# A change to a kernel

A Trainium2 kernel in Tile for eight cores. Each change is traced through the code before it is run; then its result is given, and at the end why.

## The inputs

From the reference program:

~~~python
kernel_name = 'mk_xattn_seq_d2_seqx_r2_c9be3d'
~~~

The reference program's inputs, by name, type and shape, before any split over the cores:

~~~text
x: bfloat16 [8, 100, 512]
ctx_1024: bfloat16 [8, 722, 512]
L0_xattn_wq: bfloat16 [512, 512]
L0_xattn_bq: bfloat16 [512]
L0_xattn_wk: bfloat16 [512, 512]
L0_xattn_bk: bfloat16 [512]
L0_xattn_wv: bfloat16 [512, 512]
L0_xattn_bv: bfloat16 [512]
L0_xattn_wo: bfloat16 [512, 512]
L0_xattn_bo: bfloat16 [512]
L0_xattn_ln1_g: bfloat16 [512]
L0_xattn_ln1_b: bfloat16 [512]
L0_xattn_ln2_g: bfloat16 [512]
L0_xattn_ln2_b: bfloat16 [512]
L0_xattn_w1: bfloat16 [512, 2048]
L0_xattn_b1: bfloat16 [2048]
L0_xattn_w2: bfloat16 [2048, 512]
L0_xattn_b2: bfloat16 [512]
L1_xattn_Wq: bfloat16 [512, 1024]
L1_xattn_Wk: bfloat16 [512, 1024]
L1_xattn_Wv: bfloat16 [512, 1024]
L1_xattn_Wfc: bfloat16 [1024, 512]
L1_xattn_gamma: bfloat16 [512]
L1_xattn_beta: bfloat16 [512]
~~~

## The kernel

This version passes the check below.

~~~python
from concourse import mybir
from concourse.libnrt import PhysicalAddress, get_dma_mask_from_physical, logical_to_physical_core_id
BF = mybir.dt.bfloat16
F32 = mybir.dt.float32
ACT = mybir.ActivationFunctionType
OP = mybir.AluOpType
AX = mybir.AxisListType
ENG = mybir.EngineType
SQ, SK, E = 100, 722, 512
SKP = 768
KT = 6
KN = [128] * 5 + [82]
TABLE = "natural_log_exp_and_others"
def input_shard_spec():
    b = ("core_a", "core_b", "hbm")
    return {"x": (b, None, None), "ctx_1024": (b, None, None)}
def kernel(tc, ins, outs):
    nc = tc.nc
    from contextlib import ExitStack
    from itertools import chain
    with ExitStack() as es:
        cst = es.enter_context(tc.sbuf_pool(name="cst", bufs=1))
        wk_ = es.enter_context(tc.sbuf_pool(name="work", bufs=3))
        pools = {}
        def psum(wide, narrow):
            if pools:
                pools["stack"].close()
            st = pools["stack"] = es.enter_context(ExitStack())
            pools["p1"] = st.enter_context(tc.psum_pool(name=f"p{wide}{len(names)}", bufs=wide, reuse_waits="tile"))
            pools["s"] = st.enter_context(tc.psum_pool(name=f"s{wide}{len(names)}", bufs=narrow, reuse_waits="tile"))
            names.append(wide)
        names = []
        es.enter_context(tc.manual_schedule(engines={ENG.PE, ENG.Activation, ENG.DVE, ENG.SP}))
        psum(2, 4)
        def T(shape, dt, name):
            return cst.tile(shape, dt, name=name)
        def P1T():
            return pools["p1"].tile([128, 2, 512], F32, name="p1")
        def S(shape=(128, 512), dt=F32):
            return pools["s"].tile(list(shape), dt, name="s")
        craw = T([128, KT, E], BF, "craw")
        xs = T([128, E], BF, "xs")
        ctx = ins["ctx_1024"]
        nc.sync.dma_start(out=craw[:, 0, :], in_=ctx[0, 0:128, :])
        nc.scalar.dma_start(out=craw[:, 1, :], in_=ctx[0, 128:256, :])
        nc.scalar.dma_start(out=craw[:, 2, :], in_=ctx[0, 256:384, :])
        nc.scalar.dma_start(out=craw[:, 3:5, :], in_=ctx[0, 384:640, :].rearrange("(t p) d -> p t d", p=128))
        def wtile(key, kt, n):
            return T([128, kt, n], BF, "w_" + key), ins[key][:, :].rearrange("(k p) n -> p k n", p=128)
        wk, wk_d = wtile("L0_xattn_wk", 4, 512)
        wq, wq_d = wtile("L0_xattn_wq", 4, 512)
        wv, wv_d = wtile("L0_xattn_wv", 4, 512)
        wo, wo_d = wtile("L0_xattn_wo", 4, 512)
        w1, w1_d = wtile("L0_xattn_w1", 4, 2048)
        w2, w2_d = wtile("L0_xattn_w2", 16, 512)
        Wk = [T([128, 4, 512], BF, f"Wk{i}") for i in range(2)]
        Wk_d = ins["L1_xattn_Wk"][:, :].rearrange("(k p) n -> p k n", p=128)
        Wq, Wq_d = wtile("L1_xattn_Wq", 4, 1024)
        Wv, Wv_d = wtile("L1_xattn_Wv", 4, 1024)
        Wf, Wf_d = wtile("L1_xattn_Wfc", 8, 512)
        for i in range(2):
            nc.sync.dma_start(out=Wv[:, 2 * i : 2 * i + 2, 0:512], in_=Wv_d[:, 2 * i : 2 * i + 2, 0:512])
        nc.sync.dma_start(out=craw[:82, 5, :], in_=ctx[0, 640:722, :])
        nc.sync.dma_start(out=xs[:SQ, :], in_=ins["x"][0, :, :])
        nc.sync.dma_start(out=Wk[0][:], in_=Wk_d[:, :, 0:512])
        nc.sync.dma_start(out=wk[:], in_=wk_d)
        nc.sync.dma_start(out=wq[:], in_=wq_d)
        nc.sync.dma_start(out=wv[:], in_=wv_d)
        nc.sync.dma_start(out=Wk[1][:], in_=Wk_d[:, :, 512:1024])
        nc.sync.dma_start(out=Wv[:, :, 512:1024], in_=Wv_d[:, :, 512:1024])
        nc.sync.dma_start(out=wo[:], in_=wo_d)
        for i in range(4):
            nc.sync.dma_start(out=w1[:, :, 512 * i : 512 * i + 512], in_=w1_d[:, :, 512 * i : 512 * i + 512])
        prmA = T([8, 128], BF, "prmA")
        prmC = T([12, 128], BF, "prmC")
        prmB = T([24, 128], BF, "prmB")
        for i, nme in enumerate(["ln1_g", "ln1_b"]):
            nc.scalar.dma_start(out=prmA[4 * i : 4 * i + 4, :], in_=ins["L0_xattn_" + nme][:].rearrange("(a b) -> a b", b=128))
        nc.scalar.preload_act_table_set(TABLE)
        ident = T([128, 128], BF, "ident")
        nc.gpsimd.memset(ident[:], 0.0)
        nc.gpsimd.affine_select(
            out=ident[:], in_=ident[:], compare_op=OP.not_equal, fill=1.0, base=0, pattern=[[-1, 128]], channel_multiplier=1
        )
        ones = T([1, 128], BF, "ones")
        nc.gpsimd.memset(ones[:], 1.0)
        eps_t = {}
        for e in (1e-5, 1e-6):
            t = T([128, 1], F32, "eps%d" % len(eps_t))
            nc.gpsimd.memset(t[:], e)
            eps_t[e] = t
        mv = T([128, KT + 1, 2], F32, "mv")
        nc.gpsimd.memset(mv[:], 1.0)
        for i, nme in enumerate(["bk", "bq", "bv"]):
            nc.gpsimd.dma_start(out=prmC[4 * i : 4 * i + 4, :], in_=ins["L0_xattn_" + nme][:].rearrange("(a b) -> a b", b=128))
        def bload(key):
            t = T([128, E], BF, "b_" + key)
            nc.gpsimd.dma_start(out=t[:], in_=ins[key][:].partition_broadcast(128))
            return t
        for i, (nme, r0, nr) in enumerate([("ln2_g", 0, 4), ("ln2_b", 4, 4), ("b1", 8, 16)]):
            nc.gpsimd.dma_start(out=prmB[r0 : r0 + nr, :], in_=ins["L0_xattn_" + nme][:].rearrange("(a b) -> a b", b=128))
        K0T = T([128, 4, SKP], BF, "K0T")
        QP = 112
        Q0T = T([128, 4, QP], BF, "Q0T")
        V0 = T([128, KT, 16, 33], BF, "V0")
        K1T = T([128, 8, SKP], BF, "K1T")
        V1 = T([128, KT, 16, 65], BF, "V1")
        Q1T = T([128, 8, SQ], BF, "Q1T")
        nc.gpsimd.memset(Q0T[:, :, SQ:QP], 0.0)
        nc.gpsimd.memset(K1T[:, :, SK:SKP], 0.0)
        nc.gpsimd.memset(V0[:, :, :, 32:33], 1.0)
        nc.gpsimd.memset(V1[:, :, :, 64:65], 1.0)
        sel1 = T([128, 128], BF, "sel1")
        nc.gpsimd.memset(sel1[:], 0.0)
        for r in range(2):
            nc.gpsimd.memset(sel1[64 * r : 64 * r + 1, :], 1.0)
        NM = 4
        ms = []
        for i in range(NM):
            m = T([128, 128], BF, f"m{i}")
            nc.gpsimd.memset(m[:], 0.0)
            ms.append(m)
        NP = 4
        pTs = []
        for i in range(NP):
            p = T([128, 2, KT, 128], BF, f"pT{i}")
            nc.gpsimd.memset(p[:, :, :, SQ:128], 0.0)
            pTs.append(p)
        xps = []
        for i in range(3):
            t = T([QP, 2, SKP], BF, f"xp{i}")
            nc.gpsimd.memset(t[:, :, SK:SKP], 0.0)
            xps.append(t)
        rows = T([1, 2, E], BF, "rows")
        nc.gpsimd.dma_start(out=rows[:, 0, :], in_=ins["L0_xattn_bo"][:].unsqueeze(0))
        b2B = bload("L0_xattn_b2")
        gaB = bload("L1_xattn_gamma")
        beB = bload("L1_xattn_beta")
        def rstd_of(out, var, eps):
            nc.scalar.activation(out, var, ACT.Ln, bias=eps_t[eps][: var.shape[0], :])
            nc.scalar.activation(out, out, ACT.Exp, scale=-0.5)
        every = T([128, 8, E], BF, "every")
        nc.gpsimd.memset(every[:SQ], 0.0)
        st = T([128, KT + 1, 6], F32, "st")
        rs = T([128, KT + 1, 1], F32, "rs")
        cn = T([128, KT, E], BF, "cn")
        xn = T([128, E], BF, "xn")
        cT = T([128, 4, SK], BF, "cT")
        nT = T([128, 4, SK], BF, "nT")
        def ln_stats(i, src, n):
            nc.vector.bn_stats(st[:n, i, :], src)
            nc.vector.bn_aggr(mv[:n, i, :], st[:n, i, :])
        def ln_apply(i, dst, src, n):
            nc.vector.tensor_scalar(dst, src, mv[:n, i, 0:1], rs[:n, i, :], OP.subtract, OP.mult)
        HK = [(0, 384), (384, 338)]
        def raw_tr(t):
            n = KN[t]
            ps = S((128, 4, 128), BF)
            for d in range(4):
                nc.tensor.transpose(ps[:, d, :n], craw[:n, t, d * 128 : (d + 1) * 128], ident[:n, :n])
            (nc.vector.tensor_copy if t < 2 else nc.scalar.copy)(cT[:, :, t * 128 : t * 128 + n], ps[:, :, :n])
        def ln_tr(hf, d, eng):
            k0, kw = HK[hf]
            ps = S((128, 384), BF)
            for t in range(3 * hf, 3 * hf + 3):
                n = KN[t]
                nc.tensor.transpose(
                    ps[:, t * 128 - k0 : t * 128 - k0 + n], cn[:n, t, d * 128 : (d + 1) * 128], ident[:n, :n]
                )
            if eng == 0:
                nc.vector.tensor_scalar(nT[:, d, k0 : k0 + kw], ps[:, :kw], G1[:, d : d + 1], B1[:, d : d + 1], OP.mult, OP.add)
            else:
                nc.scalar.activation(
                    nT[:, d, k0 : k0 + kw], ps[:, :kw], ACT.Identity, bias=B1[:, d : d + 1], scale=G1[:, d : d + 1]
                )
        def transp4(dst, src, scale=None, bias=None):
            ps = S((128, 4, 128), BF)
            for d in range(4):
                nc.tensor.transpose(ps[:, d, :SQ], src[:SQ, d * 128 : (d + 1) * 128], ident[:SQ, :SQ])
            if scale is None:
                nc.vector.tensor_copy(dst[:], ps[:, :, :SQ])
            else:
                for d in range(4):
                    nc.vector.tensor_scalar(
                        dst[:, d, :], ps[:, d, :SQ], scale[:, d : d + 1], bias[:, d : d + 1], OP.mult, OP.add
                    )
        def kproj(ps, j, w, src, hf):
            for d in range(4):
                yield nc.tensor.matmul(
                    ps, w[:, d, j * 128 : (j + 1) * 128], src[:, d, hf * 361 : hf * 361 + 361], start=d == 0, stop=d == 3
                )
        def vproj(ps, t, w, src, c0):
            for d in range(4):
                yield nc.tensor.matmul(
                    ps, src[:, d, t * 128 : t * 128 + KN[t]], w[:, d, c0 : c0 + 512], start=d == 0, stop=d == 3
                )
        def run(g):
            for _ in g:
                pass
        def k1_full(j):
            ps = P1T()
            for hf in range(2):
                run(kproj(ps[:, hf, :361], j % 4, Wk[j // 4], cT, hf))
            nc.scalar.copy(K1T[:, j, 0:SK].rearrange("p (h k) -> p h k", h=2), ps[:, :, :361])
        def bank(wide):
            if wide is None:
                return S()
            return P1T()[:, 0, :] if wide is True else wide
        onv = [False]
        def evac(dst, src):
            (nc.vector.tensor_copy if onv[0] else nc.scalar.copy)(dst, src)
        def k1_half(j, hf, wide=None):
            ps = bank(wide)
            yield from kproj(ps[:, :361], j % 4, Wk[j // 4], cT, hf)
            evac(K1T[:, j, hf * 361 : hf * 361 + 361], ps[:, :361])
        def k0_half(j, hf, wide=None):
            ps = bank(wide)
            yield from kproj(ps[:, :361], j, wk, nT, hf)
            if onv[0]:
                nc.vector.tensor_scalar(
                    K0T[:, j, hf * 361 : hf * 361 + 361], ps[:, :361], BK[:, j : j + 1], None, OP.add
                )
            else:
                nc.scalar.activation(
                    K0T[:, j, hf * 361 : hf * 361 + 361], ps[:, :361], ACT.Identity, bias=BK[:, j : j + 1]
                )
        def v1_half(t, hf, wide=None):
            n = KN[t]
            ps = bank(wide)
            yield from vproj(ps[:n, :], t, Wv, cT, hf * 512)
            evac(V1[:n, t, hf * 8 : hf * 8 + 8, 0:64], ps[:n, :].rearrange("p (h e) -> p h e", e=64))
        def v0_one(t, _, wide=None):
            n = KN[t]
            ps = bank(wide)
            yield from vproj(ps[:n, :], t, wv, nT, 0)
            evac(V0[:n, t, :, 0:32], ps[:n, :].rearrange("p (h e) -> p h e", e=32))
        def q_proj(dst, w, src, g, bias, n=4):
            ps = S((128, 4, 128), F32)
            for j in range(n):
                for d in range(4):
                    nc.tensor.matmul(
                        ps[:, j, :SQ], w[:, d, (g + j) * 128 : (g + j + 1) * 128], src[:, d, :], start=d == 0, stop=d == 3
                    )
            if bias is None:
                nc.scalar.copy(dst[:, g : g + n, :], ps[:, :n, :SQ])
            else:
                nc.vector.scalar_tensor_tensor(
                    dst[:, g : g + 4, :SQ],
                    ps[:, :, :SQ],
                    SC0,
                    bias.unsqueeze(2).to_broadcast([128, 4, SQ]),
                    OP.mult,
                    OP.add,
                )
        fill = []
        def unit(wide=None):
            f, a, b = fill.pop(0)
            return f(a, b, wide)
        def filler(k=1, on=False):
            onv[0] = on
            for _ in range(k):
                if fill:
                    run(unit())
            onv[0] = False
        warm = T([128, 512], BF, "warm")
        nc.vector.memset(warm[:], 0.0)
        wps = S()
        for i in range(5):
            nc.tensor.matmul(wps[:], warm[:, 0:128], warm[:])
        raw_tr(0)
        raw_tr(1)
        for t in range(5):
            ln_stats(t, craw[:, t, :], 128)
        run(v1_half(0, 0))
        raw_tr(2)
        run(v1_half(1, 0))
        raw_tr(3)
        raw_tr(4)
        run(v1_half(2, 0))
        raw_tr(5)
        rstd_of(rs[:, 0:3, 0], mv[:, 0:3, 1], 1e-5)
        run(v1_half(3, 0))
        ln_stats(5, craw[:82, 5, :], 82)
        ln_stats(6, xs[:SQ, :], SQ)
        for t in range(3):
            ln_apply(t, cn[:, t, :], craw[:, t, :], 128)
        pA_ps = S((128, 8), BF)
        nc.tensor.transpose(pA_ps[:, :8], prmA[:8, :], ident[:8, :8])
        PA = T([128, 8], F32, "PA")
        nc.vector.tensor_copy(PA[:], pA_ps[:, :8])
        G1, B1 = PA[:, 0:4], PA[:, 4:8]
        rstd_of(rs[:, 3:7, 0], mv[:, 3:7, 1], 1e-5)
        for t in range(3, 6):
            ln_apply(t, cn[: KN[t], t, :], craw[: KN[t], t, :], KN[t])
        ln_apply(6, xn[:SQ, :], xs[:SQ, :], SQ)
        run(v1_half(4, 0))
        for d in range(4):
            ln_tr(0, d, d % 2)
        run(v1_half(5, 0))
        k1_full(0)
        for d in range(4):
            ln_tr(1, d, d % 2)
        pC_ps = S((128, 12), BF)
        nc.tensor.transpose(pC_ps[:, :12], prmC[:12, :], ident[:12, :12])
        PC = T([128, 12], F32, "PC")
        nc.vector.tensor_copy(PC[:], pC_ps[:, :12])
        BK, BQ, BV = [PC[:, 4 * i : 4 * i + 4] for i in range(3)]
        SC0 = 1.0 / 32**0.5
        nc.vector.tensor_scalar(BQ, BQ, SC0, None, OP.mult)
        xnT = T([128, 4, SQ], BF, "xnT")
        transp4(xnT, xn, G1, B1)
        k1_full(1)
        run(k0_half(0, 0))
        run(k0_half(0, 1))
        q_proj(Q0T, wq, xnT, 0, BQ)
        run(k1_half(2, 0))
        OT0 = T([128, 4, SQ], BF, "OT0")
        neg1 = T([128, 2], F32, "neg1")
        nc.gpsimd.memset(neg1[:], -1.0)
        class Attn:
            def __init__(self, L):
                self.L = L
                self.QT, self.KT_, self.V, self.OT = (Q0T, K0T, V0, OT0) if L == 0 else (Q1T, K1T, V1, None)
                self.dh = 32 if L == 0 else 64
                self.R = 4 if L == 0 else 2
                self.sel = None if L == 0 else sel1
                self.scale = 1.0 / 32**0.5 if L == 0 else 1.0 / 8.0
                self.copy = nc.scalar.copy if L else nc.vector.tensor_copy
                self.mT = {}
                self.oq = None
                self.ready = None
                self.OTs = {}
                self.done = []
                self.n = 0
            def loc(self, p, k):
                h = 2 * p + k
                return h // self.R, (h % self.R) * self.dh
            def p1(self, p, k):
                j, a = self.loc(p, k)
                m = ms[p % NM]
                tl = P1T()
                for hf in range(2):
                    yield nc.tensor.matmul(
                        tl[:SQ, hf, :361],
                        self.QT[a : a + self.dh, j, :],
                        self.KT_[a : a + self.dh, j, hf * 361 : hf * 361 + 361],
                    )
                nc.vector.tensor_reduce(m[:SQ, a : a + 1], tl[:SQ, :, :361], AX.XY, OP.max, negate=True)
            def mt(self, p, ps):
                m = ms[p % NM]
                nc.tensor.transpose(ps[:, :SQ], m[:SQ, :], ident[:SQ, :SQ])
            def mt_copy(self, p, ps):
                mT = wk_.tile([128, SQ], BF, name="mT")
                self.copy(mT[:], ps[:, :SQ])
                self.mT[p] = mT
            def mtfin(self, p, upto=8, copy=None):
                ps = S((128, 3, 128), BF)
                mo = cst.tile([128, 3, SQ], BF, name=f"mo{self.n}")
                self.n += 1
                lo = hi = 1
                if p is not None:
                    nc.tensor.transpose(ps[:, 0, :SQ], ms[p % NM][:SQ, :], ident[:SQ, :SQ])
                    self.mT[p] = mo[:, 0, :]
                    lo = 0
                for j, oq in [x for x in self.done if x[0] <= upto]:
                    nc.tensor.transpose(ps[:, hi, :SQ], oq[:SQ].rearrange("p h e -> p (h e)"), ident[:SQ, :SQ])
                    self.OTs[j] = mo[:, hi, :]
                    hi += 1
                self.done = [x for x in self.done if x[0] > upto]
                (copy or self.copy)(mo[:, lo:hi, :], ps[:, lo:hi, :SQ])
            def p2(self, p, k, h, s=None):
                j, a = self.loc(p, k)
                dh = self.dh
                k0, k1 = ((0, 3, 6) if k and not self.L else (0, 2, 6))[h : h + 2]
                n = k1 - k0
                if s is None:
                    s = S()
                for i in range(n):
                    kt = k0 + i
                    yield nc.tensor.matmul(
                        s[:, i * SQ : (i + 1) * SQ],
                        self.KT_[a : a + dh, j, kt * 128 : kt * 128 + 128],
                        self.QT[a : a + dh, j, :],
                        start=i == 0,
                        stop=False,
                    )
                yield nc.tensor.matmul(
                    s[:, : n * SQ],
                    self.sel[a : a + dh, :],
                    self.mT[p][a : a + dh, :].unsqueeze(1).to_broadcast([dh, n, SQ]),
                    start=False,
                    stop=True,
                )
                nc.scalar.activation(
                    pTs[p % NP][:, k, k0:k1, :SQ],
                    s[:, : n * SQ].rearrange("p (k q) -> p k q", q=SQ),
                    ACT.Exp,
                    scale=self.scale,
                )
            def av(self, p):
                dh = self.dh
                w = dh + 1
                bank = S()
                o = bank[:, : 2 * w].rearrange("p (k e) -> p k e", k=2)
                ready, self.ready = self.ready, None
                if ready:
                    ft = bank[:, 256:320].bitcast(BF)
                    self.fin_tr(ready, ft)
                for k in (1, 0):
                    h = 2 * p + k
                    for kt in range(KT):
                        n = KN[kt]
                        nc.tensor.matmul(
                            o[:, k, :], pTs[p % NP][:n, k, kt, :], self.V[:n, kt, h, :], start=kt == 0, stop=kt == KT - 1
                        )
                ri = wk_.tile([128, 2], F32, name="ri")
                if self.L and p < 5:
                    os = wk_.tile([128, 2, w], F32, name="os")
                    nc.scalar.copy(os[:SQ], o[:SQ])
                    oq = T([128, 2, dh], BF, f"oqd{p}")
                    nc.gpsimd.tensor_tensor(ri[:SQ, :], os[:SQ, :, dh], neg1[:SQ, :], OP.pow)
                    nc.gpsimd.tensor_tensor(
                        oq[:SQ], os[:SQ, :, 0:dh], ri[:SQ, :].unsqueeze(2).to_broadcast([SQ, 2, dh]), OP.mult
                    )
                    self.done.append((p, oq))
                    return
                if self.L:
                    nc.vector.reciprocal(ri[:SQ, :], o[:SQ, :, dh])
                    oq = T([128, 2, dh], BF, f"oqd{p}")
                    nc.vector.tensor_tensor(
                        oq[:SQ], o[:SQ, :, 0:dh], ri[:SQ, :].unsqueeze(2).to_broadcast([SQ, 2, dh]), OP.mult
                    )
                    self.done.append((p, oq))
                    return
                nc.vector.reciprocal(ri[:SQ, :], o[:SQ, :, dh])
                if p % 2 == 0:
                    self.oq = wk_.tile([128, 4, dh], BF, name="oq0")
                c = 2 * (p % 2)
                nc.vector.tensor_tensor(
                    self.oq[:SQ, c : c + 2, :],
                    o[:SQ, :, 0:dh],
                    ri[:SQ, :].unsqueeze(2).to_broadcast([SQ, 2, dh]),
                    OP.mult,
                )
                if p % 2:
                    self.ready = (p // 2, self.oq)
                if ready:
                    self.fin_copy(ready, ft)
            def fin_tr(self, ready, ps):
                nc.tensor.transpose(ps[:, :SQ], ready[1][:SQ].rearrange("p h e -> p (h e)"), ident[:SQ, :SQ])
            def fin_copy(self, ready, ps):
                j = ready[0]
                nc.vector.tensor_scalar(self.OT[:, j, :], ps[:, :SQ], BV[:, j : j + 1], None, OP.add)
            def fin(self):
                ready, self.ready = self.ready, None
                ps = S((128, 128), BF)
                self.fin_tr(ready, ps)
                self.fin_copy(ready, ps)
        def inter(*gens):
            gens = [g for g in gens if g is not None]
            while gens:
                for g in list(gens):
                    try:
                        next(g)
                    except StopIteration:
                        gens.remove(g)
        def step(*gens, n=1):
            for _ in range(n):
                for g in gens:
                    next(g, None)
        fill += [(k0_half, 1, 0), (k0_half, 1, 1)] + [(v0_one, t, 0) for t in range(KT)]
        fill += [(k0_half, j, hf) for j in (2, 3) for hf in range(2)]
        fill += [(k1_half, 2, 1)] + [(k1_half, j, hf) for j in range(3, 8) for hf in range(2)]
        fill += [(v1_half, t, 1) for t in range(KT)]
        A = Attn(0)
        mx = [T([128, 2], F32, f"mx{i}") for i in range(4)]
        psum(3, 2)
        def scores(b):
            tl = [P1T(), P1T()]
            for hf in range(2):
                for k in range(2):
                    j, a = A.loc(b, k)
                    nc.tensor.matmul(
                        tl[k][:QP, hf, :361],
                        Q0T[a : a + 32, j, :],
                        K0T[a : a + 32, j, hf * 361 : hf * 361 + 361],
                    )
            for k in range(2):
                nc.vector.tensor_reduce(mx[b % 4][:QP, k : k + 1], tl[k][:QP, :, :361], AX.XY, OP.max, negate=True)
            return tl
        def expo(b, k, tl):
            nc.scalar.activation(
                xps[b % 3][:, k, 0:SK].rearrange("p (h c) -> p h c", h=2),
                tl[k][:QP, :, :361],
                ACT.Exp,
                bias=mx[b % 4][:QP, k : k + 1],
            )
        def transpose(b, k0, k1):
            nc.sync.dma_start_transpose(
                out=pTs[b % NP][:, k0:k1].rearrange("p h k q -> p (h k) q")[:, :, :QP],
                in_=xps[b % 3][:, k0:k1, :].rearrange("p h k -> p (h k)"),
            )
        def fin():
            if A.ready:
                A.fin()
        for b in range(8):
            d = b - 3
            tl = scores(b)
            filler(1)
            expo(b, 0, tl)
            if b == 7:
                transpose(b, 0, 1)
            if d >= 0:
                A.av(d)
            else:
                filler(1, True)
            expo(b, 1, tl)
            transpose(b, 1 if b == 7 else 0, 2)
            nc.sync.dma_start(out=w2[:, 2 * b : 2 * b + 2, :], in_=w2_d[:, 2 * b : 2 * b + 2, :])
            filler(1)
        nc.sync.dma_start(out=Wq[:], in_=Wq_d)
        nc.sync.dma_start(out=Wf[:], in_=Wf_d)
        filler(1, True)
        A.av(5)
        filler(1)
        filler(1, True)
        A.av(6)
        filler(1)
        psum(2, 4)
        A.av(7)
        psx = P1T()
        psx = psx[:, 0, :]
        nc.tensor.matmul(psx[:SQ, :], ident[:SQ, :SQ], xs[:SQ, :], start=True, stop=False)
        nc.tensor.matmul(psx[:SQ, :], ones[0:1, :SQ], rows[0:1, 0, :], start=False, stop=False)
        for j in range(3):
            nc.tensor.matmul(psx[:SQ, :], OT0[:, j, :], wo[:, j, :], start=False, stop=False)
        A.fin()
        filler(1)
        nc.tensor.matmul(psx[:SQ, :], OT0[:, 3, :], wo[:, 3, :], start=False, stop=True)
        PB = T([128, 24], F32, "PB")
        st2 = T([128, 6], F32, "st2")
        mv2 = T([128, 2], F32, "mv2")
        rs2 = T([128, 1], F32, "rs2")
        yn = T([128, E], BF, "yn")
        nc.vector.bn_stats(st2[:SQ, :], psx[:SQ, :])
        nc.vector.bn_aggr(mv2[:SQ, :], st2[:SQ, :])
        rstd_of(rs2[:SQ, :], mv2[:SQ, 1:2], 1e-5)
        pB_ps = S((128, 24), BF)
        nc.tensor.transpose(pB_ps[:, :24], prmB[:24, :], ident[:24, :24])
        nc.vector.tensor_copy(PB[:], pB_ps[:, :24])
        filler(3)
        G2, B2, BH = PB[:, 0:4], PB[:, 4:8], PB[:, 8:24]
        nc.vector.tensor_scalar(yn[:SQ, :], psx[:SQ, :], mv2[:SQ, 0:1], rs2[:SQ, :], OP.subtract, OP.mult)
        ynT = T([128, 4, SQ], BF, "ynT")
        nc.scalar.preload_act_table(ACT.Gelu)
        transp4(ynT, yn, G2, B2)
        filler(1)
        x1b = T([128, E], BF, "x1b")
        nc.vector.tensor_tensor(x1b[:SQ, :], psx[:SQ, :], b2B[:SQ, :], OP.add)
        hT = T([128, 16, SQ], BF, "hT")
        for g in range(4):
            ps = S((128, 4, 128))
            for j in range(4):
                i = 4 * g + j
                for d in range(4):
                    nc.tensor.matmul(
                        ps[:, j, :SQ], w1[:, d, i * 128 : (i + 1) * 128], ynT[:, d, :], start=d == 0, stop=d == 3
                    )
            for j in range(4):
                i = 4 * g + j
                nc.scalar.activation(hT[:, i, :], ps[:, j, :SQ], ACT.Gelu, bias=BH[:, i : i + 1])
        ps = [S((128, 2, 128)) for _ in range(2)]
        for d in range(4):
            nc.tensor.matmul(
                ps[d // 2][:, d % 2, :SQ], x1b[:SQ, d * 128 : (d + 1) * 128], ident[:SQ, :SQ], start=d % 2 == 0, stop=False
            )
        for i in range(16):
            for d in range(4):
                nc.tensor.matmul(
                    ps[d // 2][:, d % 2, :SQ],
                    w2[:, i, d * 128 : (d + 1) * 128],
                    hT[:, i, :],
                    start=False,
                    stop=i == 15 and d % 2 == 1,
                )
        nc.scalar.preload_act_table_set(TABLE)
        x2T = T([128, 4, SQ], BF, "x2T")
        nc.vector.tensor_copy(x2T[:, 0:2, :], ps[0][:, :, :SQ])
        nc.scalar.copy(x2T[:, 2:4, :], ps[1][:, :, :SQ])
        filler(1)
        q_proj(Q1T, Wq, x2T, 0, None, 1)
        q_proj(Q1T, Wq, x2T, 1, None, 3)
        A = Attn(1)
        def fc(j):
            nc.tensor.matmul(psz[:SQ, :], A.OTs[j], Wf[:, j, :], start=False, stop=j == 7)
        def section(b, c):
            pa, pb = (A.p1(b, 0), A.p1(b, 1)) if b < 8 else (iter(()), iter(()))
            if c >= 0:
                s10, s00, s11, s01 = S(), S(), S(), S()
                q10, q00, q11, q01 = A.p2(c, 1, 0, s10), A.p2(c, 0, 0, s00), A.p2(c, 1, 1, s11), A.p2(c, 0, 1, s01)
            else:
                q10 = q00 = q11 = q01 = iter(())
            step(pa)
            step(q10, n=4)
            step(pa, pa)
            step(q11, n=4)
            step(q00, n=2)
            step(q11)
            step(q00, n=2)
            step(q11)
            step(q01, n=4)
            step(pb)
            step(q01)
            step(pb, pb)
            if b == 0:
                q_proj(Q1T, Wq, x2T, 4, None)
            if b < 2:
                filler(1)
            return q01
        for b in range(8):
            c, d = b - 2, b - 3
            last = section(b, c)
            if b:
                A.mtfin(b - 1, d - 2)
            step(last)
            if d >= 0:
                A.av(d)
        last = section(8, 6)
        step(last)
        A.mtfin(7, 3, nc.vector.tensor_copy)
        A.av(5)
        psz = P1T()
        psz = psz[:, 0, :]
        for d in range(4):
            nc.tensor.matmul(psz[:SQ, d * 128 : (d + 1) * 128], x2T[:, d, :], ident[:], start=d == 0, stop=False)
        fc(0)
        last = section(9, 7)
        step(last)
        fc(1)
        fc(2)
        A.mtfin(None, 5, nc.vector.tensor_copy)
        A.av(6)
        fc(3)
        fc(4)
        fc(5)
        A.mtfin(None, 6)
        A.av(7)
        fc(6)
        A.mtfin(None)
        fc(7)
        st3 = T([128, 6], F32, "st3")
        mv3 = T([128, 2], F32, "mv3")
        rs3 = T([128, 1], F32, "rs3")
        nc.vector.bn_stats(st3[:SQ, :], psz[:SQ, :])
        nc.vector.bn_aggr(mv3[:SQ, :], st3[:SQ, :])
        rstd_of(rs3[:SQ, :], mv3[:SQ, 1:2], 1e-6)
        zn = T([128, E], F32, "zn")
        nc.vector.scalar_tensor_tensor(zn[:SQ, :], psz[:SQ, :], mv3[:SQ, 0:1], gaB[:SQ, :], OP.subtract, OP.mult)
        mine = T([128, E], BF, "mine")
        nc.vector.scalar_tensor_tensor(mine[:SQ, :], zn[:SQ, :], rs3[:SQ, :], beB[:SQ, :], OP.mult, OP.add)
        with tc.collective(replica_groups=[list(range(8))], shared_outs=[every[:SQ]], sems=1) as cc:
            (recv,) = cc.sems
            for arm in tc.SwitchCoreId([ENG.Pool]):
                rank = arm.logical % 8
                root = logical_to_physical_core_id(arm.logical - rank, arm.node_id_4, trn_type="TRN2")
                if rank:
                    to = PhysicalAddress.from_phys(root)
                    cc.remote_dma(
                        every[:SQ, rank, :],
                        mine[:SQ, :],
                        remote_sem=recv,
                        pid=to.pnc,
                        routing_id=to.rid,
                        dma_engine_mask=get_dma_mask_from_physical(arm.pa.phys, root),
                    )
                else:
                    cc.wait_entry_barrier(synchronizes=[every[:SQ]])
                    inc = 0
                    for r in range(1, 8):
                        src = logical_to_physical_core_id(arm.logical + r, arm.node_id_4, trn_type="TRN2")
                        inc += bin(get_dma_mask_from_physical(src, root)).count("1")
                    cc.wait_inc(recv, inc, acquire=[every[:SQ]])
        out = outs[0]
        nc.scalar.dma_start(out=out[0, :, :], in_=mine[:SQ, :])
        nc.sync.dma_start(out=out[1:8, :, :].rearrange("r p f -> p r f"), in_=every[:SQ, 1:8, :])
~~~

## The check

Each version is built for the chip and then run in the instruction-level simulator with its race detector on. The run must end, and the outputs must be finite and agree with the reference within bounds. A version can fail by a data race, a semaphore race, a deadlock, NaN or inf, wrong values, a read of memory that it has not written, or a refusal by the build. The simulator fills memory that was never written with NaN and refuses most reads of bytes that still belong to an earlier tile. Tile gives a tile its slot at its first write; tiles of one tag take their slots in the order in which the code first writes them, while other ready work may be reordered; a deadlock over slots is found when the kernel is built.

## Change 1, to the kernel above

~~~diff
--- before.py
+++ after.py
@@ -503,24 +503,29 @@
         def fin():
             if A.ready:
                 A.fin()
-        for b in range(8):
-            d = b - 3
-            tl = scores(b)
-            filler(1)
-            expo(b, 0, tl)
-            if b == 7:
-                transpose(b, 0, 1)
-            if d >= 0:
-                A.av(d)
-            else:
-                filler(1, True)
+        def second(b, tl):
             expo(b, 1, tl)
             transpose(b, 1 if b == 7 else 0, 2)
             nc.sync.dma_start(out=w2[:, 2 * b : 2 * b + 2, :], in_=w2_d[:, 2 * b : 2 * b + 2, :])
+        prev = None
+        for b in range(8):
+            d = b - 3
+            if b:
+                filler(1)
+                second(b - 1, prev)
+                if d >= 0:
+                    A.av(d)
+                elif b == 2:
+                    filler(1, True)
+            prev = scores(b)
             filler(1)
+            expo(b, 0, prev)
+            if b == 7:
+                transpose(b, 0, 1)
+        filler(1)
+        second(7, prev)
         nc.sync.dma_start(out=Wq[:], in_=Wq_d)
         nc.sync.dma_start(out=Wf[:], in_=Wf_d)
-        filler(1, True)
         A.av(5)
         filler(1)
         filler(1, True)
~~~

### Trace

1. The diff, in order.
 - The old loop body is removed. It held `scores(b)`, a filler, `expo(b, 0, tl)`, then `A.av(d)` or `filler(1, True)`, then `expo(b, 1, tl)`, the transpose, the `w2` load and a filler.
 - `second(b, tl)` is new. It holds `expo(b, 1, tl)` (P1T banks, `xps[b % 3]`, `mx[b % 4]`), the DMA transpose into `pTs[b % NP]`, and the `w2` slice load.
 - The new loop runs, for b > 0, one filler, `second(b - 1, prev)`, and then `A.av(d)` if d >= 0 or `filler(1, True)` if b == 2. After that come `scores(b)`, a filler, `expo(b, 0, prev)`, and the split transpose at b == 7.
 - After the loop come `filler(1)` and `second(7, prev)`. The old `filler(1, True)` before `A.av(5)` is gone.

2. P1T slots. `psum(3, 2)` gives three slots of two banks (6 banks) and two narrow banks, 8 in all.
 - Trip 0: `scores(0)` takes slots 0 and 1.
 - Trip 1: `second(0)` is traced before `scores(1)`, so both readers of the first pair precede the new allocations. The new tiles take slots 2 and 0, and slot 0 is freed by the max reduction and `expo(0, 0)`.
 - Trip 7: `second(6)` again precedes `scores(7)`.
 Could a slot wait close a cycle? Each released tile has all its accessors earlier in program order, so no cycle forms. `psum(2, 4)` comes after `second(7, prev)`, so no old wide tile is read after its pool is closed.

3. `xps`, `mx` and `pTs` reuse.
 - `expo(3, 0, ...)` writes `xps[0]` in trip 3. The transpose of block 0 was issued in trip 1, so the tracked read-before-write dependency covers it.
 - `second(4)` in trip 5 writes `pTs[0]`, whose reader `A.av(0)` ran in trip 3.
 - `transpose(7, 0, 1)` in trip 7 writes `pTs[3]`, read by `A.av(3)` in trip 6.
 - `mx` has four tiles and at most two are live.
 - `A.av(d)` in trip b needs block b-3. Its transpose was traced in trip b-2, which is earlier. `A.av(5)` and `A.av(6)` follow `second(5)` in trip 6 and `second(6)` in trip 7, and `A.av(7)` follows `second(7)`.

4. Transposes and loads. All DMA transposes go out on `nc.sync`, a single descriptor stream. The Trainium skill's DMA page places the corruption hazard between two transposing streams, and only one exists here. The `w2` slices b = 0..7 are each loaded once, before the GELU section. Operand shapes and dtypes are unchanged.

5. The filler queue is also a data supplier, so its items are counted. `fill` begins with item 1 `(k0_half, 1, 0)` and item 2 `(k0_half, 1, 1)`. Items 3 to 8 are `v0_one` for t = 0..5, and items 9 to 12 are `k0_half` for (2,0), (2,1), (3,0), (3,1). Items 13 to 23 are the `k1_half` calls (1 + 10), and items 24 to 29 are `v1_half(t, 1)`. Nothing pops before the loop.

6. Is V0 complete before the first `A.av`? Old order: trips 0 to 2 pop three each, 9 items, and trip 3 pops a tenth before `A.av(0)`. All of items 1 to 8 are done.
 New order:
 - Trip 0 pops item 1.
 - Trip 1 pops item 2, then item 3 (t = 0). Its d is -2 and `elif b == 2` is false, so there is no extra pop.
 - Trip 2 pops item 4 (t = 1), item 5 (t = 2) through `filler(1, True)`, and item 6 (t = 3).
 - Trip 3 pops item 7 (t = 4), runs `second(2, prev)`, and then calls `A.av(0)`.
 Item 8, `v0_one(5, 0)`, has not been traced.

7. What does `A.av(0)` read? For k in (1, 0) and kt in `range(KT)` it issues a matmul with `self.V[:n, kt, h, :]`. At kt = 5, n = 82 and h = 1 or 0, this is `V0[:82, 5, h, 0:33]`.
 Does another line write those bytes? `nc.gpsimd.memset(V0[:, :, :, 32:33], 1.0)` covers column 32 only. Columns 0:32 of tile 5 come only from `evac(V0[:n, t, :, 0:32], ...)` in `v0_one(5, ...)`, which is popped by the `filler(1)` after `scores(3)`. V0 is a unique tile in a `bufs=1` pool, so no earlier tile owned the bytes. They have never been written.
 Could the write still land first? Dependencies follow trace order, so the later evacuation is a write after this read and waits for it. The TensorE queue also keeps matmuls in program order by the Trainium skill's TensorE page, and item 8's matmuls are issued later. The read therefore meets unwritten memory on every schedule.

8. K0T at the j boundaries. `scores(2)` reads j = 1, and five items are popped by then, so items 1 and 2 are done. `scores(4)` reads j = 2, both halves. Trip 3 ends with item 8, and trip 4 pops only item 9, `(k0_half, 2, 0)`, before `scores(4)`. The hf = 1 matmul reads `K0T[a : a + 32, 2, 361:722]`, which item 10 writes only after `scores(4)`. K0T has no memset, so this is a second unwritten read, later than the first. `scores(6)` reads j = 3. Trip 5 ends with item 12 popped, so that one holds.

9. The end of the queue. New pops: 1 + 2 + 3 + 5 × 2 = 16 in the loop, and 17 with the one after it. The two after `A.av(5)` make 19, and the one after `A.av(6)` makes 20. The one after `A.fin()` makes 21, `filler(3)` makes 24, and the one after `transp4` makes 25. The one before `q_proj` makes 26, and sections 0 and 1 make 28. Item 29, `v1_half(5, 1)`, never runs, so `V1[:82, 5, 8:16, 0:64]` stays unwritten for layer 1. The old count reached 31 available calls against 29 items.

10. Weighing. Slots, transposes and buffer reuse hold. Three supply faults stand, all certain on any schedule. The first met is `A.av(0)` reading `V0[:82, 5, 0:2, 0:32]` before any write. The forecast is a read of never-written memory. A report phrased as NaN is the close alternative.

Verdict before the run: it reads memory that it has not written, or goes out of bounds (chance of passing: 2 in 100).

### Result

The version read memory that it had not written, or went out of bounds.

~~~text
concourse.bass_interp.WorkerFailure: Worker process crashed during simulation: 1 (exit code 1), 2 (exit code 1), 3 (exit code 1), 4 (exit code 1), 5 (exit code 1), 6 (exit code 1), 7 (exit code 1), 8 (exit code 1)
Worker 1 raised RuntimeError: Attempt to read data for sbuf tensor V0_167 (id: 29) accessed memory that's partially uninitialized
(The other workers' errors are in this exception's `raised`, and on stderr.)
~~~

## Trying a fix

Steps 6 and 7 hold: the message's `V0_167` is V0, partially uninitialized because item 8 follows `A.av(0)`. Steps 8 and 9 give the same shortage for K0T and V1. One more pop in trip 1, where `elif b == 2` withholds it, supplies all three.

~~~diff
--- before.py
+++ after.py
@@ -516,5 +516,5 @@
                 if d >= 0:
                     A.av(d)
-                elif b == 2:
+                else:
                     filler(1, True)
             prev = scores(b)
~~~

Trips 1 and 2 now pop three items each, so item 8 precedes `A.av(0)`, item 10 precedes `scores(4)` and item 12 precedes `scores(6)`. The loop pops 17, and item 29 runs in section 1, before layer 1 reads heads 8 to 15. The supply has no spare pop. The extra unit takes one narrow bank that its own evacuation frees. Slots and buffer reuse stay as traced, so a hidden scheduling fault is the remaining risk. Chance of passing: 90 in 100.

The patched version passed the check.

The run confirms that the patched version passes the check; it was not run on a chip. The patch cures the fault: the missing unit is popped before its reader, and the rotated loop stays whole. Of the change, only the condition `elif b == 2` is given up. No spare pop is left, where the original had two. `filler(2, True)` in trip 2 would supply the same counts. No run tested the K0T and V1 shortages alone.

## Why change 1 failed

The deciding rule comes from the code and the message: `fill` is a supply queue, and a read traced before its only writer meets unwritten bytes. Before the change, trips 0 to 2 popped three units each and trip 3 popped one before `A.av(0)`, ten in all.

A chip would be harmed too (not run). The matmuls would use whatever SBUF held for 82 context rows, and the later evacuation is ordered after that read.

The trace in hindsight. The forecast was right, and by the real cause. Step 6 decided it by counting seven pops before `A.av(0)`; step 7 tied item 8 to the bytes read. The recounts agree: 29 items, 28 pops in the failing version, 31 in the original.

The failing run confirms the V0 read. It does not show the two later faults, K0T for `scores(4)` and item 29 of V1. By count the patched version has neither: item 10 is popped before `scores(4)`, and its 29 pops match 29 items.

To carry over. When a loop that drains a work queue is rotated or its conditional pops change, count the pops before each consumer and over the whole kernel, and match them to the item that writes each operand.
